# A change to a kernel

A Trainium2 kernel in raw Bass. Each change is traced through the code before it is run; then its result is given, and at the end why.

## The inputs

From the reference program:

~~~python
kernel_name = 'mk_flamingo_gated_d4_seqx_r8_77a752'
~~~

The reference program's inputs, by name, type and shape:

~~~text
x: float32 [2, 512, 128]
ctx_1024: float32 [2, 77, 128]
mask_BxS2_ff1: float32 [2, 77]
g_xattn: float32 [4]
g_ffn: float32 [4]
L0_xattn_hW: float32 [128, 128]
L0_xattn_hb: float32 [128]
L0_xattn_cW: float32 [128, 128]
L0_xattn_cb: float32 [128]
L0_xattn_qW: float32 [128, 128]
L0_xattn_qb: float32 [128]
L0_xattn_kW: float32 [128, 128]
L0_xattn_kb: float32 [128]
L0_xattn_vW: float32 [128, 128]
L0_xattn_vb: float32 [128]
L0_xattn_oW: float32 [128, 128]
L0_xattn_ob: float32 [128]
L0_ffn_w1: float32 [512, 128]
L0_ffn_b1: float32 [512]
L0_ffn_w2: float32 [128, 512]
L0_ffn_b2: float32 [128]
L1_xattn_fm_w: float32 [8, 8]
L1_xattn_fm_b: float32 [8]
L1_xattn_fc_w: float32 [128, 256]
L1_xattn_fc_b: float32 [128]
L1_ffn_router_w: float32 [8, 128]
L1_ffn_router_b: float32 [8]
L1_ffn_gate_w: float32 [8, 512, 128]
L1_ffn_up_w: float32 [8, 512, 128]
L1_ffn_down_w: float32 [8, 128, 512]
L2_xattn_W_q: float32 [128, 128]
L2_xattn_W_k: float32 [128, 128]
L2_xattn_W_v: float32 [128, 128]
L2_xattn_W_o: float32 [128, 128]
L2_xattn_b_o: float32 [128]
L2_ffn_router_w: float32 [8, 128]
L2_ffn_gate_w: float32 [8, 352, 128]
L2_ffn_up_w: float32 [8, 352, 128]
L2_ffn_down_w: float32 [8, 128, 352]
L3_xattn_wq: float32 [128, 128]
L3_xattn_wk: float32 [128, 128]
L3_xattn_wv: float32 [128, 128]
L3_xattn_ln_gamma: float32 [128]
L3_xattn_ln_beta: float32 [128]
L3_xattn_dense_w: float32 [128, 128]
L3_xattn_dense_b: float32 [128]
L3_ffn_w1: float32 [512, 128]
L3_ffn_b1: float32 [512]
L3_ffn_w2: float32 [128, 512]
L3_ffn_b2: float32 [128]
~~~

## The kernel

This version passes the check below. Parts that the changes do not touch are left out, as marked.

~~~python
from contextlib import ExitStack
import concourse.bass as bass
from concourse import mybir
ALU = mybir.AluOpType
ACT = mybir.ActivationFunctionType
AX = mybir.AxisListType
F32 = mybir.dt.float32
F16 = mybir.dt.float16
BF16 = mybir.dt.bfloat16
F8 = mybir.dt.float8e4
P = 128
D = 128
B, S, CTX = 2, 512, 77
TPB = S // P
NT = B * TPB
HEADS, HD = 16, 8
KEYS = HEADS * CTX
CHUNKS = -(-KEYS // P)
KEYS_PAD = CHUNKS * P
SPAN = 3
# ... lines 21 to 26 stand in the diff
def layout(parts):
    out, at = {}, 0
    for name, width in parts:
        out[name] = (at, width)
        at += width
    return out, at
PACKS = {
    "pack_a": [("ident", P), ("hW", D), ("qWT", D), ("cWT", D), ("kWT", D), ("vWT", D), ("oWT", D),
               ("ctxT", B * CTX), ("hb", 1), ("cb", 1), ("qb", 1), ("kb", 1), ("vb", 1)],
    "pack_b": [("w1T", 4 * D), ("w2T", 4 * D), ("b1", 4)],
# ... lines 37 to 49 stand in the diff
        sems = {}
        def sem(name):
            if name not in sems:
                sems[name] = ctx.enter_context(nc.semaphore(name))
            return sems[name]
        packed = {name: sb(name + "_sb", [P, LAYOUTS[name][1]]) for name in PACKS}
        def w(name):
            for pack, (at, _) in LAYOUTS.items():
                if name in at:
                    o, n = at[name]
                    return packed[pack][:, o:o + n]
            raise KeyError(name)
        rows = sb("rows", [P, ROW_LEN])
        def row(name):
            o, n = ROW_AT[name]
            return rows[:, o:o + n]
# ... lines 66 to 70 left out
        ident, ones = w("ident"), w("ones")
        ctxT = w("ctxT")
        tg = sb("tg", [P, 8])
        ring = [sb(f"x{i}", [P, NT, D]) for i in range(3)]
        xs = [ring[i % 3] for i in range(9)]
# ... lines 76 to 84 left out
        yT = sb("yT", [P, B, S])
        bank = [ctx.enter_context(nc.psum_tensor(f"bank{i}", [P, 512], F32)) for i in range(8)]
        arena = sb("arena", [P, 9728])
        at = [0]
        def region(shape, dt=F32, restart=False):
            if restart:
                at[0] = 0
            n = 1
            for m in shape[1:]:
                n *= m
            words = n * mybir.dt.size(dt) // 4
            ap = arena[0:shape[0], at[0]:at[0] + words]
            at[0] += words
            assert at[0] <= 9728
            if dt != F32:
                ap = ap.bitcast(dt)
            names = "abcd"[:len(shape) - 1]
            if len(shape) > 2:
                ap = ap.rearrange(f"p ({' '.join(names)}) -> p {' '.join(names)}", **dict(zip(names, shape[1:])))
            return ap
# ... lines 105 to 130 left out
        at[0] = B * 2 * S
        zv = region([CTX, B, D])
        v1 = region([CTX, B, HEADS, 17])
        v2 = region([CTX, B, HEADS, 9])
        kf = region([P, 2, B * CTX])
        k2T = region([P, B * CTX])
        qf = region([P, B, 2, S], restart=True)
        mx = sb("mx", [P, 2, HEADS])
        sh = region([P, 2, HEADS, CTX])
        pr = region([P, 2, KEYS_PAD])
        prT = region([P, 2, 2, KEYS_PAD], F16)
        recs = sb("recs", [P, 2, HEADS])
        on = sb("on", [P, 2, HEADS, 16])
        on2 = sb("on2", [P, 2, HEADS, 8])
# ... lines 145 to 160 stand in the diff
        rs3 = sb("rs3", [CTX, 2 * B])
        vaug = sb("vaug", [CTX, B, D + HEADS])
        kvb = sb("kvb", [P, B, D + HEADS])
        stq = sb("stq", [P, NT, 6])
        mvq = sb("mvq", [P, NT, 2])
        rsq = sb("rsq", [P, NT])
        q3 = region([P, NT, D], restart=True)
        q3T = region([P, B, S])
        z3 = sb("z3", [P, NT, HEADS])
        a3 = region([P, NT, D])
        a3T = region([P, B, S])
        o3 = region([P, NT, D])
        f1r = region([P, 4, D])
        f2r = region([P, 4 * D])
        kv3 = region([CTX, 2, B, D])
# ... lines 176 to 179 left out
        regroup = w("sel")[:, 0:HD * P]
# ... lines 181 to 190 left out
        h3 = region([P, 4, B, S], restart=True)
        h3b = region([P, 4, B, S], BF16)
        yq = region([P, B, S])
        yqb = region([P, B, S], BF16)
        hmx = sb("hmx", [P, 8])
        e3 = region([P, NT, D])
# ... lines 197 to 204 stand in the diff
            for b in range(B):
                sp.dma_start(xs[0][:, TPB * b:TPB * b + TPB, :],
                             x_in[b].rearrange("(t p) d -> p t d", p=P)).then_inc(sem(f"x_in{b}"), 16)
            sp.dma_start(rows[:, :], rows_in.partition_broadcast(P)).then_inc(sem("rows_in"), 16)
            for name in ("pack_b", "pack_c", "pack_d"):
                sp.dma_start(packed[name][:, :], packs[name]).then_inc(sem(name[-1] + "_in"), 16)
            sp.dma_start(g1_sb[:, :, :], gate1).then_inc(sem("g1_in"), 16)
            sp.dma_start(u1_sb[:, :, :], up1).then_inc(sem("u1_in"), 16)
# ... lines 213 to 222 stand in the diff
                             xs[8][:, TPB * b:TPB * b + TPB, :]).then_inc(sem("stored"), 16)
            sp.wait_ge(sem("stored"), 32)
        @block.gpsimd
        def _(pool):
# ... lines 227 to 231 left out
            def link(ins):
                chain[0] += 1
                ins.then_inc(sem("pool_chain"), 1)
                pool.wait_ge(sem("pool_chain"), chain[0])
            def rstds(out_, var, eps, done):
                n, m = out_.shape
                link(pool.tensor_tensor(out_, var, eps[0:n, 0:m], ALU.add))
                pool.tensor_tensor(out_, out_, mhalf[0:n, 0:m], ALU.pow).then_inc(sem(done), 1)
            def gated_bias(l, name, g):
                if l == 0:
                    pool.wait_ge(sem("rows_in"), 16)
                    pool.wait_ge(sem("tg"), 1)
                link(pool.tensor_scalar(tgb[:, :], row(name), tg[:, g:g + 1], None, ALU.mult))
                for b in range(B):
                    if l == 0:
                        pool.wait_ge(sem(f"x_in{b}"), 16)
                    else:
                        pool.wait_ge(sem("x_done"), B * (l - 1) + b + 1)
                    for t in range(TPB * b, TPB * b + TPB):
                        link(pool.tensor_tensor(xb[:, t, :], xs[l][:, t, :], tgb[:, :], ALU.add))
            def norm(l):
# ... lines 253 to 267 stand in the diff
            for k in range(2):
                for b in range(B):
                    pool.wait_ge(sem("q3_var"), B * k + b + 1)
# ... lines 271 to 281 left out
        def _(pe):
            def mm(o, l, r, start=True, stop=True):
                return pe.matmul(o, lhsT=l, rhs=r, start=start, stop=stop, skip_group_check=True)
            def norm_T(l):
                for b in range(B):
                    i = B * l + b
                    if i >= 1:
                        pe.wait_ge(sem("yT"), i)
# ... lines 290 to 295 left out
            def prep0():
                pe.wait_ge(sem("a_in"), 16)
                mm(bank[1][:, 0:D], w("hW"), w("qWT")).then_inc(sem("prep0_ps"), 1)
                mm(bank[1][:, D:D + 1], w("qWT"), w("hb")).then_inc(sem("prep0_ps"), 1)
                mm(bank[2][:, 0:B * CTX], w("cWT"), ctxT).then_inc(sem("prep0_ps"), 1)
                pe.wait_ge(sem("cT"), 1)
                mm(bank[3][:, 0:B * CTX], w("kWT"), cT[:, :]).then_inc(sem("prep0_ps"), 1)
# ... lines 303 to 305 left out
            def att0():
                pe.wait_ge(sem("prep0"), 4)
                for b in range(B):
                    pe.wait_ge(sem("yT"), b + 1)
                    mm(bank[5 + b][:, :], wqc[:, :], yT[:, b, :]).then_inc(sem("q0_ps"), 1)
# ... lines 311 to 321 left out
                for b in range(B):
                    pe.wait_ge(sem("pT0"), b + 1)
                    mm(bank[5 + b][:, :], v0[:, b, :], pT0[:, b, :]).then_inc(sem("o0_ps"), 1)
# ... lines 325 to 329 left out
            def ffn0():
                pe.wait_ge(sem("b_in"), 16)
                for b in range(B):
                    pe.wait_ge(sem("yT"), B + b + 1)
# ... lines 334 to 350 left out
            def prep1():
# ... lines 352 to 354 left out
                for g in range(2):
                    mm(bank[5][:, g * 256:g * 256 + B * CTX], bdg[:, g, :, :, :].rearrange("p h s e -> p (h s e)"), ctxT).then_inc(sem("kf_ps"), 1)
# ... lines 357 to 369 left out
            def prep2():
# ... lines 371 to 373 left out
                mm(bank[5][:, 0:B * CTX], w("Wk"), ctxT).then_inc(sem("k2_ps"), 1)
# ... lines 375 to 386 left out
            def head_att(k):
# ... lines 388 to 391 left out
                def queries(b):
                    l = 2 + 2 * k
                    pe.wait_ge(sem("yT"), B * l + b + 1)
                    if k == 0:
                        for g in range(2):
# ... lines 397 to 400 left out
                            mm(bank[1 + g][:, :], bdg[:, g, :, :, :].rearrange("p h s e -> p (h s e)"), yT[:, b, :]).then_inc(sem("qf_ps"), 1)
                    else:
# ... lines 403 to 406 left out
                        mm(bank[1][:, :], w("Wq"), yT[:, b, :]).then_inc(sem("qf_ps"), 1)
# ... lines 408 to 468 left out
                for t in range(NT + 2):
# ... lines 470 to 475 left out
                    if t >= 2:
                        projection(t - 2)
                    if 1 <= t <= NT:
# ... lines 479 to 488 stand in the diff
                    if b == 0:
                        pe.wait_ge(sem("x_done"), B * l)
# ... lines 491 to 530 stand in the diff
                    for b in range(B):
                        ins = mm(bank[5][0:CTX, (2 * j + b) * D:(2 * j + b + 1) * D],
                                 ctxT[:, b * CTX:(b + 1) * CTX], w(name))
                ins.then_inc(sem("kv3_ps"), 1)
                pe.wait_ge(sem("kvn"), 1)
                for b in range(B):
                    ins = mm(bank[6][:, b * 256:b * 256 + D + HEADS], kvn[:, 0, b, :], vaug[:, b, :])
# ... lines 538 to 545 left out
            def att3():
                l = 6
                for b in range(B):
                    pe.wait_ge(sem("yT"), B * l + b + 1)
# ... lines 550 to 560 left out
                for b in range(B):
# ... lines 562 to 566 left out
                    if b == 0:
                        pe.wait_ge(sem("regroup_in"), 16)
# ... lines 569 to 580 left out
            def spread_max(n):
                pe.wait_ge(sem("gm"), n + 1)
                pe.transpose(bank[7][0:1, 0:P], gm[:, n:n + 1], ident).then_inc(sem("gmT_ps"), 1)
                pe.wait_ge(sem("gmr"), n + 1)
                mm(bank[7][:, P:P + 1], ones[0:1, :], gmr[0:1, n:n + 1]).then_inc(sem("gmb_ps"), 1)
            def ffn3():
                spread_max(0)
                pe.wait_ge(sem("fqT"), 1)
                for b in range(B):
                    pe.wait_ge(sem("yqb"), b + 1)
                    for c in range(4):
# ... lines 592 to 595 left out
                        mm(bank[1 + c][:, :], f1qT[:, c, :], yqb[:, b, :]).then_inc(sem("h3_ps"), 1)
                spread_max(1)
                for n in range(2):
                    pe.wait_ge(sem("rowd"), n + 1)
                    mm(bank[0][:, n * P:n * P + P], ones, rowd[:, n, :]).then_inc(sem("rowb_ps"), 1)
# ... lines 601 to 628 left out
        def _(act):
            def norm_T(l):
                for b in range(B):
                    i = B * l + b
                    act.wait_ge(sem("yT_ps"), i + 1)
                    act.activation(yT[:, b, :], bank[0][:, :], ACT.Copy).then_inc(sem("yT"), 1)
            def prep0():
# ... lines 636 to 638 left out
                act.activation(wqc[:, :], bank[1][:, 0:D], ACT.Copy).then_inc(sem("prep0"), 1)
# ... lines 640 to 643 left out
                act.activation(v0[:, :, :], bank[4][0:CTX, 0:B * D].rearrange("p (b d) -> p b d", b=B),
                               ACT.Copy).then_inc(sem("prep0"), 1)
            def gates():
                act.wait_ge(sem("rows_in"), 16)
                act.activation(tg[:, :], rows[:, 0:8], ACT.Tanh).then_inc(sem("tg"), 1)
            def att0():
# ... lines 650 to 657 left out
                for b in range(B):
                    act.wait_ge(sem("pT0_ps"), b + 1)
                    act.activation(pT0[:, b, :], bank[3 + b][0:CTX, :], ACT.Copy).then_inc(sem("pT0"), 1)
# ... lines 661 to 680 left out
            def prep2():
                act.wait_ge(sem("k2_ps"), 1)
                act.activation(k2T[:, :], bank[5][:, 0:B * CTX], ACT.Copy).then_inc(sem("k2"), 1)
                for b in range(B):
                    act.wait_ge(sem("v2_ps"), B)
                    act.activation(v2[:, b, :, 0:8],
                                   bank[6][0:CTX, b * D:b * D + D].rearrange("p (h e) -> p h e", h=HEADS),
                                   ACT.Copy).then_inc(sem("v2"), 1)
            def head_att(k):
# ... lines 690 to 696 left out
                else:
                    for b in range(B):
                        act.wait_ge(sem("qf_ps"), 2 * B + b + 1)
                        act.activation(qf[:, b, 0, :], bank[1][:, :], ACT.Copy).then_inc(sem("qf"), 1)
                scale = float(D if k == 0 else HD) ** -0.5
                def probs(t, j):
                    i = NT * k + t
# ... lines 704 to 709 stand in the diff
                    act.activation(pr[:, t % 2, h0 * CTX:h1 * CTX], sh[:, t % 2, h0:h1, :]
                                   .rearrange("p h k -> p (h k)"), ACT.Exp, scale=scale).then_inc(sem("pr"), 1)
                def turned(t, j):
                    i = NT * k + t
# ... lines 714 to 717 left out
                    act.activation(prT[:, t % 2, 0, c0 * P:c1 * P], bank[2 + j][:, 0:(c1 - c0) * P], ACT.Copy)\
                        .then_inc(sem("prT"), 1)
                def out_T(t):
# ... lines 721 to 724 left out
                    act.activation(onT[:, t % 2, 0:nh * P], bank[1][:, 0:nh * P], ACT.Copy).then_inc(sem("onT"), 1)
                for t in range(NT + 2):
                    if t >= 2:
                        out_T(t - 2)
                    for j in range(3):
                        if t < NT:
                            probs(t, j)
# ... lines 732 to 765 stand in the diff
                    .then_inc(sem("kv3"), 1)
                act.wait_ge(sem("fqT_ps"), 1)
                b7 = bank[7][:, :].bitcast(BF16)
                act.activation(f1qT[:, :, :].rearrange("p c d -> p (c d)"), b7[:, 0:4 * P], ACT.Copy)
                act.activation(f2qT[:, :, :].rearrange("p c d -> p (c d)"), b7[:, 4 * P:8 * P], ACT.Copy)\
                    .then_inc(sem("fqT"), 1)
            def att3():
                for b in range(B):
                    act.wait_ge(sem("q3T_ps"), b + 1)
                    act.activation(q3T[:, b, :], bank[3 + b][:, :], ACT.Copy).then_inc(sem("q3T"), 1)
                for b in range(B):
                    act.wait_ge(sem("spread_used"), TPB * (b + 1))
                    act.activation(a3T[:, b, :], bank[3 + b][:, :], ACT.Copy).then_inc(sem("a3T"), 1)
# ... lines 779 to 812 left out
        def _(dve):
            chain = [0]
            def link(ins):
                chain[0] += 1
                ins.then_inc(sem("dve_chain"), 1)
                dve.wait_ge(sem("dve_chain"), chain[0])
            def tt(o, a, b, op):
                return dve.tensor_tensor(o, a, b, op)
            def tiles(b):
                return slice(TPB * b, TPB * b + TPB)
            def over(ap, n):
                return ap.unsqueeze(2).to_broadcast([ap.shape[0], ap.shape[1], n])
            def along(ap, n):
                return ap.unsqueeze(1).to_broadcast([ap.shape[0], n, ap.shape[1]])
            def norm(l):
                for b in range(B):
                    if l == 0:
                        dve.wait_ge(sem(f"x_in{b}"), 16)
# ... lines 831 to 838 left out
                for b in range(B):
                    dve.wait_ge(sem("ln_rstd"), B * l + b + 1)
                    for t in range(TPB * b, TPB * b + TPB):
                        dve.tensor_scalar(y[:, t, :], xs[l][:, t, :], mv[:, t, 0:1], rstd[:, t:t + 1],
                                          ALU.subtract, ALU.mult).then_inc(sem("y"), 1)
            def att0():
                for b in range(B):
# ... lines 846 to 848 left out
                    tt(s0[:, b, :, :], s_ps, over(m0[:, tiles(b)], CTX), ALU.subtract).then_inc(sem("s0"), 1)
# ... lines 850 to 855 left out
                for b in range(B):
                    dve.wait_ge(sem("o0_ps"), b + 1)
                    dve.scalar_tensor_tensor(oq0[:, b, :], bank[5 + b][:, :], w("vb"), qT0[:, b, :], ALU.add,
                                             ALU.add).then_inc(sem("oq0"), 1)
                for b in range(B):
                    dve.wait_ge(sem("a0_ps"), b + 1)
                    dve.wait_ge(sem("pool_chain"), POOL_LINKS[0][b])
                    dve.scalar_tensor_tensor(xs[1][:, tiles(b), :], bank[1 + b][:, :]
                                             .rearrange("p (t d) -> p t d", t=TPB), tg[:, 0:1],
                                             xb[:, tiles(b), :], ALU.mult, ALU.add).then_inc(sem("x_done"), 1)
            def ffn0():
                link(dve.tensor_copy(b2q[:, :], row("b2")))
                for b in range(B):
# ... lines 869 to 871 left out
                    dve.scalar_tensor_tensor(xs[2][:, tiles(b), :], o16[:, tiles(b), :], tg[:, 4:5],
                                             xs[1][:, tiles(b), :], ALU.mult, ALU.add).then_inc(sem("x_done"), 1)
            def prep1():
# ... lines 875 to 880 left out
                for pm in range(2):
                    src = bd[:, :, :].rearrange("p (g h) e -> p g h e", g=2)
# ... lines 883 to 892 left out
                for g in range(2):
                    dve.wait_ge(sem("kf"), g + 1)
                    for b in range(B):
                        tt(kblk1[:, b, 8 * g:8 * g + 8, :], along(kf[:, g, b * CTX:(b + 1) * CTX], 8),
                           over(w("mask16"), CTX), ALU.mult).then_inc(sem("kblk"), 1)
                for b in range(B):
                    dve.wait_ge(sem("vb1_ps"), b + 1)
                    full = vfull[:, :, 0:17]
# ... lines 901 to 904 left out
                    tt(lo, full, hi, ALU.subtract).then_inc(sem("vb1"), 1)
            def prep2():
                dve.wait_ge(sem("k2"), 1)
                for b in range(B):
                    tt(kblk2[:, b, :, :], along(k2T[:, b * CTX:(b + 1) * CTX], HEADS),
                       over(w("mask8"), CTX), ALU.mult).then_inc(sem("kblk"), 1)
                for b in range(B):
                    dve.wait_ge(sem("vb2_ps"), b + 1)
                    full = vfull[:, :, 0:9]
# ... lines 914 to 917 left out
                    tt(lo, full, hi, ALU.subtract).then_inc(sem("vb2"), 1)
            def head_att(k):
# ... lines 920 to 941 left out
                def add(t):
                    i = NT * k + t
                    dve.wait_ge(sem("ha_ps"), i + 1)
                    if t % TPB == 0:
                        dve.wait_ge(sem("pool_chain"), POOL_LINKS[l][t // TPB])
                    ins = dve.scalar_tensor_tensor(xs[l + 1][:, t, :], bank[1][:, 2 * P:3 * P], tg[:, 1 + k:2 + k],
                                                   xb[:, t, :], ALU.mult, ALU.add)
                    ins.then_inc(sem("x_tile"), 1)
                    if t % TPB == TPB - 1:
                        dve.wait_ge(sem("x_tile"), i + 1)
                        dve.tensor_copy(junk[:, 0:1], xs[l + 1][:, t, 0:1]).then_inc(sem("x_done"), 1)
                def low(t):
                    i = NT * k + t
                    for j, (c0, c1) in enumerate(((0, 4), (4, 8), (8, CHUNKS))):
# ... lines 956 to 958 left out
                        tt(prT[:, t % 2, 1, c0 * P:c1 * P], bank[2 + j][:, 0:(c1 - c0) * P],
                           prT[:, t % 2, 0, c0 * P:c1 * P], ALU.subtract).then_inc(sem("prT_lo"), 1)
                for t in range(NT + 2):
# ... lines 962 to 965 left out
                    if t >= 2:
                        add(t - 2)
                    if 1 <= t <= NT:
                        normalise(t - 1)
            def first_of(b, one, value, masked):
                s = tiles(b)
                link(tt(one[:, s, :], masked, over(value, 8), ALU.is_equal))
                link(tt(rank[:, s, :], one[:, s, :], along(w("earliest"), TPB), ALU.mult))
                link(dve.tensor_reduce(rmax[:, s], rank[:, s, :], AX.X, ALU.max))
# ... lines 975 to 992 stand in the diff
                        link(dve.tensor_scalar(rank[:, s, :], one1[:, s, :], -3.0e38, None, ALU.mult))
# ... lines 994 to 1034 stand in the diff
                for n in range(4):
                    ins = dve.bn_stats(st3[:, n, :], flat[:, n, :])
                link(ins)
                for n in range(4):
                    ins = dve.bn_aggr(mv3[:, n, :], st3[:, n, :])
                ins.then_inc(sem("c3_var"), 1)
                link(dve.tensor_reduce(sw[:, 0:4], w("fw1").rearrange("p (c d) -> p c d", c=4), AX.X, ALU.max,
                                       apply_absolute_value=True))
                link(dve.tensor_reduce(sw[:, 4:5], w("fw2"), AX.X, ALU.max, apply_absolute_value=True))
                link(dve.tensor_scalar(sw[:, :], sw[:, :], 1e-8, 1.0 / 127.0, ALU.max, ALU.mult))
                link(dve.reciprocal(isw[:, :], sw[:, :]))
                for c in range(4):
                    ins = dve.tensor_scalar(f1r[:, c, :], w("fw1")[:, c * D:c * D + D], isw[:, c:c + 1], ROUND,
                                            ALU.mult, ALU.add)
                link(dve.tensor_scalar(f2r[:, :], w("fw2"), isw[:, 4:5], ROUND, ALU.mult, ALU.add))
# ... lines 1050 to 1090 left out
            def att3():
# ... lines 1092 to 1118 left out
                for b in range(B):
# ... lines 1120 to 1137 left out
                    dve.scalar_tensor_tensor(xs[7][:, tiles(b), :], d, tg[:, 3:4], xs[6][:, tiles(b), :],
                                             ALU.mult, ALU.add).then_inc(sem("x_done"), 1)
            def spread_max(n, col):
                dve.wait_ge(sem("gmT_ps"), n + 1)
                dve.tensor_reduce(gmr[0:1, n:n + 1], bank[7][0:1, 0:P], AX.X, ALU.max).then_inc(sem("gmr"), 1)
# ... lines 1143 to 1145 left out
            def ffn3():
                for b in range(B):
                    dve.wait_ge(sem("yT"), B * 7 + b + 1)
                dve.tensor_reduce(gm[:, 0:1], yT[:, :, :], AX.XY, ALU.max).then_inc(sem("gm"), 1)
# ... lines 1150 to 1164 left out
                dve.tensor_reduce(gm[:, 1:2], hmx[:, :], AX.X, ALU.max).then_inc(sem("gm"), 1)
# ... lines 1166 to 1181 left out
                for b in range(B):
# ... lines 1183 to 1187 left out
                    dve.scalar_tensor_tensor(xs[8][:, tiles(b), :], d, tg[:, 7:8], xs[7][:, tiles(b), :],
                                             ALU.mult, ALU.add).then_inc(sem("x_done"), 1)
# ... lines 1190 to 1192 left out
            dve.wait_ge(sem("tg"), 1)
            dve.wait_ge(sem("rows_in"), 16)
# ... lines 1195 to 1212 left out
def kernel(**inputs):
# ... lines 1214 to 1232 left out
    parts = {
        "ident": np.eye(P, dtype=np.float32), "hW": a["L0_xattn_hW"], "qWT": a["L0_xattn_qW"].T,
        "cWT": a["L0_xattn_cW"].T, "kWT": a["L0_xattn_kW"].T, "vWT": a["L0_xattn_vW"].T, "oWT": a["L0_xattn_oW"].T,
        "ctxT": a["ctx_1024"].reshape(B * CTX, D).T,
# ... lines 1237 to 1239 left out
        "mask8": (p[:, None] // HD == np.arange(HEADS)).astype(np.float32),
        "mask16": (p[:, None] // 16 == np.arange(8)).astype(np.float32),
        "fm": np.tile(a["L1_xattn_fm_w"].T, (HEADS, 1)), "fmb": np.tile(a["L1_xattn_fm_b"], HEADS)[:, None],
        "sign": np.where(p // HD % 2 == 0, 1.0, -1.0).astype(np.float32)[:, None],
        "fcT": chunks(a["L1_xattn_fc_w"].T), "vmask": vmask.reshape(P, -1), "r1T": a["L1_ffn_router_w"].T,
        "sel": sel.astype(np.float32), "Wk": a["L2_xattn_W_k"], "Wv": a["L2_xattn_W_v"],
        "Wq": a["L2_xattn_W_q"], "Wo": a["L2_xattn_W_o"], "r2T": a["L2_ffn_router_w"].T,
# ... lines 1247 to 1252 stand in the diff
              for name, spec in PACKS.items()}
    row_parts = {"gx": a["g_xattn"], "gf": a["g_ffn"], "ob": a["L0_xattn_ob"], "b2": a["L0_ffn_b2"],
                 "fmb_row": np.tile(a["L1_xattn_fm_b"], HEADS), "fcb": a["L1_xattn_fc_b"], "r1b": a["L1_ffn_router_b"],
                 "bo": a["L2_xattn_b_o"], "gamma": a["L3_xattn_ln_gamma"], "beta": a["L3_xattn_ln_beta"],
                 "db": a["L3_xattn_dense_b"]}
    arrays["rows_in"] = np.concatenate([row_parts[n] for n, _ in ROWS])
    arrays["x_in"] = a["x"]
    def by_input(m):
        return np.ascontiguousarray(m.transpose(2, 0, 1))
    def by_hidden(m):
        e, d, f = m.shape
        n = -(-f // P)
        full = np.zeros((e, n * P, d), m.dtype)
        full[:, :f] = m.transpose(0, 2, 1)
        return np.ascontiguousarray(full.reshape(e, n, P, d).transpose(2, 0, 1, 3))
    arrays["gate1"], arrays["up1"] = by_input(a["L1_ffn_gate_w"]), by_input(a["L1_ffn_up_w"])
    arrays["down1"] = by_hidden(a["L1_ffn_down_w"])
    arrays["gate2"], arrays["up2"] = by_input(a["L2_ffn_gate_w"]), by_input(a["L2_ffn_up_w"])
    arrays["down2"] = by_hidden(a["L2_ffn_down_w"])
    arrays["regroup"] = np.ascontiguousarray(
        ((p[:, None, None] % 16 == p[None, None, :] // HD) & (np.arange(HD)[None, :, None] == p[None, None, :] % HD))
        .astype(np.float32).reshape(P, HD * P))
# ... lines 1275 to 1281 stand in the diff
~~~

## The check

Each version is built for the chip and then run in the instruction-level simulator with its race detector on. The run must end, and the outputs must be finite and agree with the reference within bounds. A version can fail by a data race, a semaphore race, a deadlock, NaN or inf, wrong values, a read of memory that it has not written, or a refusal by the build. The simulator fills memory that was never written with NaN and refuses most reads of bytes that still belong to an earlier tile.

## Change 1, to the kernel above

~~~diff
--- before.py
+++ after.py
@@ -21,6 +21,9 @@
 BANK_HEADS = ((0, 6), (6, 11), (11, 16))
 E1, F1 = 8, 512
 E2, F2 = 8, 352
+TOKENS = B * S
+TILES1 = 2 * TOKENS // P + E1 - 1
+TILES2 = TOKENS // P + E2 - 1
 ROUND = 12582912.0
 def first_head(c):
     return min(c * P // CTX, HEADS - SPAN)
@@ -37,13 +40,14 @@
     "pack_c": [("mask8", HEADS), ("mask16", 8), ("fm", HD), ("fmb", 1), ("sign", 1), ("fcT", 2 * D),
                ("vmask", CHUNKS * SPAN), ("r1T", E1), ("sel", KEYS_PAD), ("Wk", D), ("Wv", D)],
     "pack_d": [("Wq", D), ("Wo", D), ("r2T", E2), ("wq", D), ("wk", D), ("wv", D), ("dw", D), ("em", B),
-               ("fw1", 4 * D), ("fw2", 4 * D), ("fb1", 4), ("fb2", 1), ("ones", P), ("earliest", E1)],
+               ("fw1", 4 * D), ("fw2", 4 * D), ("fb1", 4), ("fb2", 1), ("ones", P), ("earliest", E1), ("before", P),
+               ("below", E1 * E1), ("tile_at", TILES1)],
 }
 LAYOUTS = {name: layout(parts) for name, parts in PACKS.items()}
 ROWS = [("gx", 4), ("gf", 4), ("ob", D), ("b2", D), ("fmb_row", D), ("fcb", D), ("r1b", E1), ("bo", D),
         ("gamma", D), ("beta", D), ("db", D)]
 ROW_AT, ROW_LEN = layout(ROWS)
-def build(nc, x_in, packs, rows_in, gate1, up1, down1, gate2, up2, down2, regroup_in, out):
+def build(nc, x_in, packs, rows_in, gate1, up1, down1, gate2, up2, down2, regroup_in, routed, results, out):
     with ExitStack() as ctx:
         def sb(name, shape, dt=F32):
             return ctx.enter_context(nc.sbuf_tensor(name, shape, dt))
@@ -145,16 +149,32 @@
         onT = sb("onT", [P, 2, 2 * D])
         lg = sb("lg", [P, NT, 8])
         top = sb("top", [P, NT, 2])
-        one1 = sb("one1", [P, NT, 8])
-        one2 = sb("one2", [P, NT, 8])
+        one = sb("one", [P, 2, NT, 8])
+        picked = sb("picked", [P, NT, 8], BF16)
         rank = sb("rank", [P, NT, 8])
         rmax = sb("rmax", [P, NT])
         gap = sb("gap", [P, NT])
         gts = sb("gts", [P, NT, 2])
-        wts = sb("wts", [P, NT, 8])
+        beforeb = sb("beforeb", [P, P], BF16)
+        onesb = sb("onesb", [P, P], BF16)
+        ntiles = sb("ntiles", [P, E1])
+        base = sb("base", [P, E1])
+        slotf = sb("slotf", [P, 2 * NT])
+        slot = sb("slot", [P, 2 * NT], mybir.dt.uint32)
+        experts = sb("experts", [1, TILES1])
+        tile_expert = sb("tile_expert", [1, TILES1], mybir.dt.int32)
+        pile = region([P, E1, E1], restart=True)
+        place = region([P, NT, 8])
+        chosen = region([P, 2, NT, 8])
+        past = region([1, TILES1, E1])
         sg = region([P, 2, F1], restart=True)
         hh = region([P, 2, F1])
         hT = region([P, 2, F1])
+        xsl = region([P, 2, D])
+        xslT = region([P, 2, D])
+        ysl = region([P, 2, D])
+        got = arena[:, 0:2 * NT * D].rearrange("p (j t d) -> p j t d", j=2, t=NT)
+        zeros = arena[:, 9728 - 8 * D:9728].rearrange("p (t d) -> p t d", t=8)
         d2_sb = d1_sb[:, :, 0:3, :]
         st3 = sb("st3", [CTX, 2 * B, 6])
         mv3 = sb("mv3", [CTX, 2 * B, 2])
@@ -197,8 +217,15 @@
         rowd = region([P, 2, P])
         rowb = region([P, 2, P])
         block = ctx.enter_context(nc.Block())
-        def tile3(name, n):
-            return row(name).unsqueeze(1)
+        def steps(eng, n, depth, ahead, step):
+            first = depth + (n - ahead - depth) % 2
+            for s in range(first):
+                step(s, s // 2, s % 2, s)
+            with eng.Fori(0, (n - ahead - first) // 2) as m:
+                for j in (first, first + 1):
+                    step(m * 2 + j, m + j // 2, j % 2, n - ahead - 1)
+            for s in range(n - ahead, n + depth):
+                step(s, s // 2, s % 2, s)
         @block.sync
         def _(sp):
             sp.dma_start(packed["pack_a"][:, :], packs["pack_a"]).then_inc(sem("a_in"), 16)
@@ -213,10 +240,29 @@
             sp.dma_start(d1_sb[:, :, :, :], down1).then_inc(sem("d1_in"), 16)
             sp.dma_start(g2_sb[:, :, :], gate2).then_inc(sem("g2_in"), 16)
             sp.dma_start(u2_sb[:, :, :], up2).then_inc(sem("u2_in"), 16)
+            sp.wait_ge(sem("zeros"), 1)
+            for t0 in range(0, TILES1, 8):
+                n = min(8, TILES1 - t0)
+                sp.dma_start(routed[t0 * P:(t0 + n) * P, :].rearrange("(t p) d -> p t d", p=P),
+                             zeros[:, 0:n, :]).then_inc(sem("zeroed"), 16)
             sp.wait_ge(sem("vb2_ps"), B)
             sp.dma_start(regroup, regroup_in).then_inc(sem("regroup_in"), 16)
-            sp.wait_ge(sem("moe1_down"), NT * E1)
+            def moe(k, n):
+                sp.wait_ge(sem("scattered"), 16 * 2 * NT if k == 0 else 16 * 3 * NT)
+                def step(s, half, odd, at):
+                    if at < n:
+                        if at >= 2:
+                            sp.wait_ge(sem(f"xT_ps{k}"), s - 1)
+                        sp.dma_start(xsl[:, odd, :], routed[bass.ds(s * P, P), :]).then_inc(sem(f"xsl{k}{odd}"), 16)
+                    if at >= 5:
+                        sp.wait_ge(sem(f"ysl{k}"), s - 4)
+                        sp.dma_start(results[bass.ds((s - 5) * P, P), :], ysl[:, 1 - odd, :])\
+                            .then_inc(sem(f"res{k}{1 - odd}"), 16)
+                steps(sp, n, 5, 0, step)
+            moe(0, TILES1)
+            sp.wait_ge(sem("moe1_down"), TILES1)
             sp.dma_start(d2_sb, down2).then_inc(sem("d2_in"), 16)
+            moe(1, TILES2)
             for b in range(B):
                 sp.wait_ge(sem("x_done"), 7 * B + b + 1)
                 sp.dma_start(out[b].rearrange("(t p) d -> p t d", p=P),
@@ -253,15 +299,34 @@
                 for b in range(B):
                     pool.wait_ge(sem("ln_var"), B * l + b + 1)
                     rstds(rstd[:, TPB * b:TPB * b + TPB], mv[:, TPB * b:TPB * b + TPB, 1], eps5, "ln_rstd")
+            def moe(k):
+                n = TILES1 if k == 0 else TILES2
+                if k == 0:
+                    pool.wait_ge(sem("zeroed"), 16 * -(-TILES1 // 8))
+                pool.wait_ge(sem("slot"), k + 1)
+                for j in range(2 - k):
+                    for t in range(NT):
+                        pool.indirect_dma_start(routed, bass.IndirectOffsetOnAxis(ap=slot[:, j * NT + t:j * NT + t + 1], axis=0),
+                                                y[:, t, :], None).then_inc(sem("scattered"), 16)
+                pool.wait_ge(sem(f"res{k}0"), 16 * ((n + 1) // 2))
+                pool.wait_ge(sem(f"res{k}1"), 16 * (n // 2))
+                for t in range(NT):
+                    for j in range(2 - k):
+                        pool.indirect_dma_start(got[:, j, t, :], None, results,
+                                                bass.IndirectOffsetOnAxis(ap=slot[:, j * NT + t:j * NT + t + 1], axis=0))\
+                            .then_inc(sem(f"got{t // 2}"), 16)
+            pool.memset(zeros[:, :, :], 0.0).then_inc(sem("zeros"), 1)
             norm(0)
             gated_bias(0, "ob", 0)
             norm(1)
             norm(2)
             gated_bias(2, "fcb", 1)
             norm(3)
+            moe(0)
             norm(4)
             gated_bias(4, "bo", 2)
             norm(5)
+            moe(1)
             pool.wait_ge(sem("c3_var"), 1)
             rstds(rs3[:, :], mv3[:, :, 1], eps6, "c3_rstd")
             norm(6)
@@ -479,10 +544,9 @@
                         products(t - 1)
             def moe(k):
                 l = 3 + 2 * k
-                F, E = (F1, E1) if k == 0 else (F2, E2)
+                F, n = (F1, TILES1) if k == 0 else (F2, TILES2)
                 gw, uw, dw = (g1_sb, u1_sb, d1_sb) if k == 0 else (g2_sb, u2_sb, d2_sb)
                 FC = -(-F // P)
-                N = NT * E
                 rw = w("r1T") if k == 0 else w("r2T")
                 for b in range(B):
                     pe.wait_ge(sem("yT"), B * l + b + 1)
@@ -491,40 +555,63 @@
                     for t in range(TPB):
                         ins = mm(bank[2 + b][:, t * 8:t * 8 + 8], yT[:, b, t * P:t * P + P], rw)
                     ins.then_inc(sem("lg_ps"), 1)
-                pe.wait_ge(sem("lg"), 2 * k + 2)
+                pe.wait_ge(sem("picked"), B * (k + 1))
+                pe.wait_ge(sem("bf_consts"), 2)
+                flat = picked[:, :, :].rearrange("p t e -> p (t e)")
+                mm(bank[2][:, 0:NT * 8], beforeb[:, :], flat, stop=False)
+                for s in range(1, NT):
+                    mm(bank[2][:, s * 8:NT * 8], onesb[:, :], flat[:, 0:(NT - s) * 8], start=False, stop=False)
+                for t in range(NT):
+                    ins = mm(bank[2][:, NT * 8:NT * 8 + 8], onesb[:, :], picked[:, t, :], start=False, stop=t == NT - 1)
+                ins.then_inc(sem("rank_ps"), 1)
                 for name in (("g1_in", "u1_in", "d1_in") if k == 0 else ("g2_in", "u2_in", "d2_in")):
                     pe.wait_ge(sem(name), 16)
-                def gate_up(i):
-                    t, e = divmod(i, E)
-                    if i >= 2:
-                        pe.wait_ge(sem(f"hh{k}"), i - 1)
-                    q = yT[:, t // TPB, (t % TPB) * P:(t % TPB) * P + P]
-                    mm(bank[4 + 2 * (i % 2)][:, 0:F], q, gw[:, e, :]).then_inc(sem(f"gate_ps{k}"), 1)
-                    mm(bank[5 + 2 * (i % 2)][:, 0:F], q, uw[:, e, :]).then_inc(sem(f"up_ps{k}"), 1)
-                def turn(i):
-                    pe.wait_ge(sem(f"hh{k}"), i + 1)
-                    if i >= 2:
-                        pe.wait_ge(sem(f"hT{k}"), i - 1)
+                pe.wait_ge(sem("tile_expert"), k + 1)
+                def expert(s):
+                    return pe.value_load(tile_expert[0:1, bass.ds(s, 1)], min_val=0, max_val=7)
+                def tile_T(s, half, odd, at):
+                    pe.wait_ge(sem(f"xsl{k}{odd}"), half * 16 + 16)
+                    if at >= 1:
+                        pe.wait_ge(sem(f"xslT{k}"), s)
+                    pe.transpose(bank[0][:, 0:P], xsl[:, odd, :], ident).then_inc(sem(f"xT_ps{k}"), 1)
+                def gate_up(s, odd, at):
+                    pe.wait_ge(sem(f"xslT{k}"), s + 1)
+                    if at >= 2:
+                        pe.wait_ge(sem(f"hh{k}"), s - 1)
+                    e = expert(s)
+                    for j, (m, done) in enumerate(((gw, "gate_ps"), (uw, "up_ps"))):
+                        mm(bank[4 + 2 * odd + j][:, 0:F], xslT[:, odd, :],
+                           m[:, bass.ds(e, 1), :].rearrange("p a f -> p (a f)")).then_inc(sem(f"{done}{k}"), 1)
+                def turn(s, odd, at):
+                    pe.wait_ge(sem(f"hh{k}"), s + 1)
+                    if at >= 2:
+                        pe.wait_ge(sem(f"hT{k}"), s - 1)
                     for c in range(FC):
-                        n = min(P, F - c * P)
-                        ins = pe.transpose(bank[2 + i % 2][0:n, c * P:c * P + P], hh[:, i % 2, c * P:c * P + n], ident)
+                        m = min(P, F - c * P)
+                        ins = pe.transpose(bank[2 + odd][0:m, c * P:c * P + P], hh[:, odd, c * P:c * P + m], ident)
                     ins.then_inc(sem(f"hT_ps{k}"), 1)
-                def down(i):
-                    pe.wait_ge(sem(f"hT{k}"), i + 1)
-                    if i >= 2:
-                        pe.wait_ge(sem(f"acc{k}"), i - 1)
+                def down(s, odd, at):
+                    pe.wait_ge(sem(f"hT{k}"), s + 1)
+                    if at >= 1:
+                        pe.wait_ge(sem(f"ysl{k}"), s)
+                    e = expert(s)
                     for c in range(FC):
-                        n = min(P, F - c * P)
-                        ins = mm(bank[i % 2][:, 0:D], hT[0:n, i % 2, c * P:c * P + P], dw[0:n, i % E, c, :],
+                        m = min(P, F - c * P)
+                        ins = mm(bank[1][:, 0:D], hT[0:m, odd, c * P:c * P + P],
+                                 dw[0:m, bass.ds(e, 1), c, :].rearrange("p a d -> p (a d)"),
                                  start=c == 0, stop=c == FC - 1)
                     ins.then_inc(sem(f"moe{k + 1}_down"), 1)
-                for i in range(N + 2):
-                    if i < N:
-                        gate_up(i)
-                    if 1 <= i <= N:
-                        turn(i - 1)
-                    if i >= 2:
-                        down(i - 2)
+                def step(s, half, odd, at):
+                    if at < n:
+                        gate_up(s, odd, at)
+                    if at + 1 < n:
+                        tile_T(s + 1, half + odd, 1 - odd, at + 1)
+                    if 1 <= at <= n:
+                        turn(s - 1, 1 - odd, at - 1)
+                    if at >= 2:
+                        down(s - 2, odd, at - 2)
+                tile_T(0, 0, 0, 0)
+                steps(pe, n, 2, 1, step)
             def prep3():
                 pe.wait_ge(sem("d_in"), 16)
                 for j, name in enumerate(("wk", "wv")):
@@ -704,6 +791,7 @@
                     if j == 0 and t >= 2:
                         act.wait_ge(sem("prT_ps"), 3 * (i - 2) + 3)
                     elif j == 0 and t == 0:
+                        act.wait_ge(sem("zeroed"), 16 * -(-TILES1 // 8))
                         act.wait_ge(sem("pr_pad"), 1)
                     h0, h1 = BANK_HEADS[j]
                     act.wait_ge(sem("sh"), 3 * i + j + 1)
@@ -732,34 +820,42 @@
                         if 1 <= t <= NT:
                             turned(t - 1, j)
             def moe(k):
-                F, E = (F1, E1) if k == 0 else (F2, E2)
+                F, n = (F1, TILES1) if k == 0 else (F2, TILES2)
                 FC = -(-F // P)
                 if k == 0:
                     for b in range(B):
                         act.wait_ge(sem("gap"), b + 1)
                         act.activation(gts[:, TPB * b:TPB * b + TPB, 1], gap[:, TPB * b:TPB * b + TPB], ACT.Exp)\
                             .then_inc(sem("gexp"), 1)
-                N = NT * E
-                def gate(i):
-                    act.wait_ge(sem(f"gate_ps{k}"), i + 1)
-                    if i >= 2:
-                        act.wait_ge(sem(f"hh{k}"), i - 1)
-                    act.activation(sg[:, i % 2, 0:F], bank[4 + 2 * (i % 2)][:, 0:F], ACT.Silu).then_inc(sem(f"sg{k}"), 1)
-                def turn(i):
-                    act.wait_ge(sem(f"hT_ps{k}"), i + 1)
-                    if i >= 2:
-                        act.wait_ge(sem(f"moe{k + 1}_down"), i - 1)
+                def tile_T(s, odd, at):
+                    act.wait_ge(sem(f"xT_ps{k}"), s + 1)
+                    if at >= 2:
+                        act.wait_ge(sem(f"up_ps{k}"), s - 1)
+                    act.activation(xslT[:, odd, :], bank[0][:, 0:P], ACT.Copy).then_inc(sem(f"xslT{k}"), 1)
+                def gate(s, odd, at):
+                    act.wait_ge(sem(f"gate_ps{k}"), s + 1)
+                    if at >= 2:
+                        act.wait_ge(sem(f"hh{k}"), s - 1)
+                    act.activation(sg[:, odd, 0:F], bank[4 + 2 * odd][:, 0:F], ACT.Silu).then_inc(sem(f"sg{k}"), 1)
+                def turn(s, odd, at):
+                    act.wait_ge(sem(f"hT_ps{k}"), s + 1)
+                    if at >= 2:
+                        act.wait_ge(sem(f"moe{k + 1}_down"), s - 1)
                     full = F // P
-                    ins = act.activation(hT[:, i % 2, 0:full * P], bank[2 + i % 2][:, 0:full * P], ACT.Copy)
+                    ins = act.activation(hT[:, odd, 0:full * P], bank[2 + odd][:, 0:full * P], ACT.Copy)
                     if FC > full:
-                        ins = act.activation(hT[0:F - full * P, i % 2, full * P:FC * P],
-                                             bank[2 + i % 2][0:F - full * P, full * P:FC * P], ACT.Copy)
+                        ins = act.activation(hT[0:F - full * P, odd, full * P:FC * P],
+                                             bank[2 + odd][0:F - full * P, full * P:FC * P], ACT.Copy)
                     ins.then_inc(sem(f"hT{k}"), 1)
-                for i in range(N + 1):
-                    if i < N:
-                        gate(i)
-                    if i >= 1:
-                        turn(i - 1)
+                def step(s, half, odd, at):
+                    if at < n:
+                        gate(s, odd, at)
+                    if at + 1 < n:
+                        tile_T(s + 1, 1 - odd, at + 1)
+                    if 1 <= at <= n:
+                        turn(s - 1, 1 - odd, at - 1)
+                tile_T(0, 0, 0)
+                steps(act, n, 2, 1, step)
             def prep3():
                 act.wait_ge(sem("kv3_ps"), 1)
                 act.activation(kv3[:, :, :, :].rearrange("p j b d -> p (j b d)"), bank[5][0:CTX, :], ACT.Copy)\
@@ -975,18 +1071,21 @@
                 link(tt(one[:, s, :], rank[:, s, :], over(rmax[:, s], 8), ALU.is_equal))
             def moe(k):
                 l = 3 + 2 * k
-                F, E = (F1, E1) if k == 0 else (F2, E2)
+                F, n = (F1, TILES1) if k == 0 else (F2, TILES2)
+                J = 2 - k
                 dve.wait_ge(sem("d_in"), 16)
+                if k == 0:
+                    dve.tensor_copy(beforeb[:, :], w("before")).then_inc(sem("bf_consts"), 1)
+                    dve.tensor_copy(onesb[:, :], ones).then_inc(sem("bf_consts"), 1)
                 for b in range(B):
                     s = tiles(b)
+                    one1, one2 = one[:, 0], one[:, 1]
                     dve.wait_ge(sem("lg_ps"), B * k + b + 1)
                     lg_ps = bank[2 + b][:, 0:TPB * 8].rearrange("p (t e) -> p t e", e=8)
                     if k == 0:
-                        ins = tt(lg[:, s, :], lg_ps, along(row("r1b"), TPB), ALU.add)
+                        link(tt(lg[:, s, :], lg_ps, along(row("r1b"), TPB), ALU.add))
                     else:
-                        ins = dve.tensor_copy(lg[:, s, :], lg_ps)
-                    ins.then_inc(sem("lg"), 1)
-                    dve.wait_ge(sem("lg"), 2 * k + b + 1)
+                        link(dve.tensor_copy(lg[:, s, :], lg_ps))
                     link(dve.tensor_reduce(top[:, s, 0], lg[:, s, :], AX.X, ALU.max))
                     first_of(b, one1, top[:, s, 0], lg[:, s, :])
                     if k == 0:
@@ -994,41 +1093,63 @@
                         link(tt(lg[:, s, :], lg[:, s, :], rank[:, s, :], ALU.add))
                         link(dve.tensor_reduce(top[:, s, 1], lg[:, s, :], AX.X, ALU.max))
                         first_of(b, one2, top[:, s, 1], lg[:, s, :])
+                        tt(picked[:, s, :], one1[:, s, :], one2[:, s, :], ALU.add).then_inc(sem("picked"), 1)
                         tt(gap[:, s], top[:, s, 1], top[:, s, 0], ALU.subtract).then_inc(sem("gap"), 1)
-                        dve.wait_ge(sem("gexp"), b + 1)
-                        link(dve.tensor_scalar(gap[:, s], gts[:, s, 1], 1.0, None, ALU.add))
-                        link(dve.reciprocal(gts[:, s, 0], gap[:, s]))
-                        link(dve.tensor_scalar(gts[:, s, 0], gts[:, s, 0], tg[:, 5:6], None, ALU.mult))
-                        link(tt(gts[:, s, 1], gts[:, s, 1], gts[:, s, 0], ALU.mult))
-                        link(tt(wts[:, s, :], one1[:, s, :], over(gts[:, s, 0], 8), ALU.mult))
-                        link(tt(one2[:, s, :], one2[:, s, :], over(gts[:, s, 1], 8), ALU.mult))
-                        link(tt(wts[:, s, :], wts[:, s, :], one2[:, s, :], ALU.add))
                     else:
-                        link(dve.tensor_scalar(wts[:, s, :], one1[:, s, :], tg[:, 6:7], None, ALU.mult))
-                N = NT * E
-                def hidden(i):
-                    dve.wait_ge(sem(f"sg{k}"), i + 1)
-                    dve.wait_ge(sem(f"up_ps{k}"), i + 1)
-                    if i >= 2:
-                        dve.wait_ge(sem(f"hT_ps{k}"), i - 1)
-                    tt(hh[:, i % 2, 0:F], sg[:, i % 2, 0:F], bank[5 + 2 * (i % 2)][:, 0:F], ALU.mult)\
+                        dve.tensor_copy(picked[:, s, :], one1[:, s, :]).then_inc(sem("picked"), 1)
+                dve.wait_ge(sem("rank_ps"), k + 1)
+                link(dve.tensor_scalar(ntiles[:, :], bank[2][:, NT * 8:NT * 8 + 8], 1.0 / P, (P - 1) / (2.0 * P),
+                                       ALU.mult, ALU.add))
+                link(dve.tensor_scalar(ntiles[:, :], ntiles[:, :], ROUND, ROUND, ALU.add, ALU.subtract))
+                below = w("below").rearrange("p (e f) -> p e f", e=E1)
+                link(tt(pile[:, :, :], along(ntiles[:, :], E1), below, ALU.mult))
+                link(dve.tensor_reduce(base[:, :], pile[:, :, :], AX.X, ALU.add))
+                link(tt(place[:, :, :], bank[2][:, 0:NT * 8].rearrange("p (t e) -> p t e", e=8), along(base[:, :], NT), ALU.add))
+                for j in range(J):
+                    ins = tt(chosen[:, j, :, :], one[:, j, :, :], place[:, :, :], ALU.mult)
+                link(ins)
+                link(dve.tensor_reduce(slotf[:, 0:J * NT], chosen[:, 0:J, :, :].rearrange("p j t e -> p (j t) e"),
+                                       AX.X, ALU.add))
+                dve.tensor_copy(slot[:, 0:J * NT], slotf[:, 0:J * NT]).then_inc(sem("slot"), 1)
+                link(tt(past[:, 0:n, :], over(w("tile_at")[0:1, 0:n], E1), along(base[0:1, :], n), ALU.is_ge))
+                link(dve.tensor_reduce(experts[:, 0:n], past[:, 0:n, :], AX.X, ALU.add))
+                dve.tensor_scalar(tile_expert[:, 0:n], experts[:, 0:n], -1.0, None, ALU.add)\
+                    .then_inc(sem("tile_expert"), 1)
+                if k == 0:
+                    dve.wait_ge(sem("gexp"), B)
+                    link(dve.tensor_scalar(gap[:, :], gts[:, :, 1], 1.0, None, ALU.add))
+                    link(dve.reciprocal(gts[:, :, 0], gap[:, :]))
+                    link(dve.tensor_scalar(gts[:, :, 0], gts[:, :, 0], tg[:, 5:6], None, ALU.mult))
+                    link(tt(gts[:, :, 1], gts[:, :, 1], gts[:, :, 0], ALU.mult))
+                def hidden(s, odd, at):
+                    dve.wait_ge(sem(f"sg{k}"), s + 1)
+                    dve.wait_ge(sem(f"up_ps{k}"), s + 1)
+                    if at >= 2:
+                        dve.wait_ge(sem(f"hT_ps{k}"), s - 1)
+                    tt(hh[:, odd, 0:F], sg[:, odd, 0:F], bank[5 + 2 * odd][:, 0:F], ALU.mult)\
                         .then_inc(sem(f"hh{k}"), 1)
-                def add(i):
-                    t, e = divmod(i, E)
-                    dve.wait_ge(sem(f"moe{k + 1}_down"), i + 1)
-                    src = xs[l] if e == 0 else xs[l + 1]
-                    if i:
-                        dve.wait_ge(sem(f"acc{k}"), i)
-                    dve.scalar_tensor_tensor(xs[l + 1][:, t, :], bank[i % 2][:, 0:D], wts[:, t, e:e + 1],
-                                             src[:, t, :], ALU.mult, ALU.add).then_inc(sem(f"acc{k}"), 1)
-                    if i % (TPB * E) == TPB * E - 1:
-                        dve.wait_ge(sem(f"acc{k}"), i + 1)
+                def result(s, half, odd, at):
+                    dve.wait_ge(sem(f"moe{k + 1}_down"), s + 1)
+                    if at >= 2:
+                        dve.wait_ge(sem(f"res{k}{odd}"), half * 16)
+                    dve.tensor_copy(ysl[:, odd, :], bank[1][:, 0:D]).then_inc(sem(f"ysl{k}"), 1)
+                def step(s, half, odd, at):
+                    if at < n:
+                        hidden(s, odd, at)
+                    if at >= 2:
+                        result(s - 2, half - 1, odd, at - 2)
+                steps(dve, n, 2, 0, step)
+                for t in range(NT):
+                    if t % 2 == 0:
+                        dve.wait_ge(sem(f"got{t // 2}"), 64 if k == 0 else 96)
+                    g = gts[:, t, 0:1] if k == 0 else tg[:, 6:7]
+                    link(dve.scalar_tensor_tensor(xs[l + 1][:, t, :], got[:, 0, t, :], g, xs[l][:, t, :],
+                                                  ALU.mult, ALU.add))
+                    if k == 0:
+                        link(dve.scalar_tensor_tensor(xs[l + 1][:, t, :], got[:, 1, t, :], gts[:, t, 1:2],
+                                                      xs[l + 1][:, t, :], ALU.mult, ALU.add))
+                    if t % TPB == TPB - 1:
                         dve.tensor_copy(junk[:, 0:1], xs[l + 1][:, t, 0:1]).then_inc(sem("x_done"), 1)
-                for i in range(N + 2):
-                    if i < N:
-                        hidden(i)
-                    if i >= 2:
-                        add(i - 2)
             def prep3():
                 dve.wait_ge(sem("kv3"), 1)
                 flat = kv3[:, :, :, :].rearrange("p j b d -> p (j b) d")
@@ -1247,6 +1368,9 @@
         "wq": a["L3_xattn_wq"], "wk": a["L3_xattn_wk"], "wv": a["L3_xattn_wv"], "dw": a["L3_xattn_dense_w"],
         "em": pad(a["mask_BxS2_ff1"].T), "fw1": chunks(a["L3_ffn_w1"]), "fw2": a["L3_ffn_w2"],
         "fb1": cols(a["L3_ffn_b1"]), "fb2": cols(a["L3_ffn_b2"]), "ones": np.ones((P, P), np.float32),
+        "before": (p[:, None] < p).astype(np.float32),
+        "below": np.tile((P * np.tril(np.ones((E1, E1), np.float32), -1)).reshape(-1), (P, 1)),
+        "tile_at": np.tile(np.arange(TILES1, dtype=np.float32) * P, (P, 1)),
         "earliest": np.tile(np.arange(E1, 0, -1, dtype=np.float32), (P, 1)),
     }
     arrays = {name: np.ascontiguousarray(np.concatenate([parts[n] for n, _ in spec], axis=1))
@@ -1275,7 +1399,9 @@
     nc = bacc.Bacc("TRN2", target_bir_lowering=False, num_devices=1)
     dram = {n: nc.dram_tensor(n, v.shape, mybir.dt.from_np(v.dtype), kind="ExternalInput").ap()
             for n, v in arrays.items()}
+    routed = nc.dram_tensor("routed", (TILES1 * P, D), F32).ap()
+    results = nc.dram_tensor("results", (TILES1 * P, D), F32).ap()
     out = nc.dram_tensor("out", (B, S, D), F32, kind="ExternalOutput").ap()
     build(nc, dram["x_in"], {n: dram[n] for n in PACKS}, dram["rows_in"], dram["gate1"], dram["up1"],
-          dram["down1"], dram["gate2"], dram["up2"], dram["down2"], dram["regroup"], out)
+          dram["down1"], dram["gate2"], dram["up2"], dram["down2"], dram["regroup"], routed, results, out)
     return run_bass_kernel_spmd(nc, [arrays], core_ids=[0]).results[0]["out"]
~~~

### Trace

1. Hunks in order.
- Constants: TOKENS=1024, TILES1=16+7=23, TILES2=8+7=15.
- pack_d gains `before`, `below`, `tile_at`. `build` gains DRAM `routed` and `results`.
- Buffers: `one`, `picked`, `beforeb`, `onesb`, `ntiles`, `base`, `slot`, `tile_expert` are new. Arena views are `pile`, `place`, `chosen`, `past`, `xsl`, `xslT`, `ysl`, `got`, `zeros`. `wts` goes.
- `steps` replaces `tile3` and builds the `Fori` loops.
- SP: three zeroing DMAs, `moe(0)`, the `moe1_down` count, `moe(1)`.
- Pool: memset of `zeros`, scatters and gathers.
- PE: rank matmuls in bank 2, transposes in bank 0, down in bank 1, dynamic expert.
- ACT: `zeroed` wait, `tile_T`, `gate`, `turn`.
- DVE: slot arithmetic, `hidden`, `result`, final combine.
- Host: three constant tables and two DRAM tensors.

2. Arena, in words. `qf` 0-2048, `sh` to 4512, `pr` (2*1280) to 7072, `prT` to 9632. `zeros` is 8704-9728, so it meets only `prT` among these. ACT writes `prT` first, and `act.wait_ge(sem("zeroed"), 16 * -(-TILES1 // 8))` waits 48 = 3 DMAs before the first `probs`. The DVE low half follows ACT's half. Layer-0 regions in lines 105-130 are left out, so their distance from 8704 cannot be checked.

3. MoE views: `pile` 0-64, `place` to 128, `chosen` to 256, `past` to 440. Then `sg` 0-1024, `hh` to 2048, `hT` to 3072, `xsl` to 3328, `xslT` to 3584, `ysl` to 3840. Could `sg` overwrite `past` early? PE starts gates only after `tile_expert`, which follows the linked reads. `got` 0-2048 covers `sg` and `hh`, but Pool waits for every `res`, hence after all hidden work. The pads of `pr` (5744-5792, 7024-7072) are untouched for the second attention.

4. Does `k2T` (3444-3598) collide with `ysl`, and can SP block? SP waits `vb2_ps` before `moe(0)`. If PE `prep2` ran after PE `moe(0)`, the tile loads would never be issued. The call order is in omitted lines. `v1`, `v2`, `kf` and `k2T` lie side by side, and the old SP placed this wait before `moe1_down`. Both point to `prep2` running before attention 0, but no printed line settles it. This stays a residual risk.

5. Rank arithmetic. `before[k,m]=k<m` as lhsT gives the count of earlier tokens in a tile; shifts s=1..7 add whole earlier tiles. The first matmul has start set and clears bank 2's bits; columns 64-71 then receive start=False onto clear bits, so the first overwrites and seven add. That is the rule on PSUM in the Trainium skill. Logits in bank 2 are read before `picked` reaches 2(k+1).

6. Tile counts. c=0 gives 0.496 to 0, c=1 gives 0.504 to 1, c=128 gives 1.496 to 1, c=129 gives 1.504 to 2. The ROUND add then subtract goes through the engine's fp32 compute. `below[e,f]` is 128 for f<e, so `base` is a multiple of 128. The total is at most 23 tiles (15 for one choice). Slots are distinct, so no scatter index repeats. For an empty expert, bases tie and `is_ge` counts past it to the one that owns the tile. Trailing tiles give 7, within `max_val=7`.

7. `steps`. PE and ACT, n=23, ahead=1: first=2+(20%2)=2, ten trips cover 2..21, tail 22..24. n=15: first=2, six trips to 13, tail 14..16. DVE, ahead=0: first=3, loops 3..22 and 3..14. SP, depth 5: first=5, nine trips 5..22, tail 23..27. The parity of j equals that of s, and m+j//2 is s//2. In the first loop trip `at` is large, so guarded waits appear early: down(0) waits ysl 0, turn(1) waits hT 0, result(1) waits res 0. All are non-negative and harmless.

8. xsl slots. Tile 2's load waits `xT_ps` >= 1, so tile 0 is transposed. PE waits half*16+16 on its parity semaphore: tiles 0, 2, 4 give 16, 32, 48. The next same-parity load cannot be in flight before that wait, so increments do not mix. At tile 22 the wait is 192, twelve loads.

9. ysl slots. result(2) waits res0 >= 16 and result(3) waits res1 >= 16. SP stores tile s-5 after ysl >= s-4, onto parity 1-odd. Totals are 12 and 11 for n=23, 8 and 7 for n=15, matching Pool's waits. Can SP block? down(s-5) is at PE step s-3, needing xsl s-2, already issued. No cycle appears.

10. PSUM and operands. tile_T(s+1) waits xslT for the earlier bank-0 read. Down(s) waits ysl >= s for bank 1. gate_up(s) waits hh >= s-1, freeing banks 4-7. turn(0) writes bank 2 after hh >= 1, issued behind the linked reads of rank. `hT` on ACT waits moe_down >= s-1, `xslT` waits up_ps >= s-1, `hh` waits hT_ps >= s-1. No Pool operand is in PSUM.

11. DRAM. Scatters wait for zeroing, loads wait for 256 and then 384 on `scattered`, and gathers wait for all stores. `got{t//2}` gets 2*2*16=64, then 32 more to 96, exactly the waits. Unused rows are zeros or old finite activations, and every gathered row was stored. The second scatter follows DVE's second `slot`, behind all first gathers. `y` is rewritten only after the result chain, which includes `scattered`. Whether the detector judges unordered scatters by actual rows is not stated by the Trainium skill; the actual rows are disjoint.

12. DVE tail. `gexp` is waited at B after both `gap` increments, so ACT is never starved. The combine links each add; `x_done` still rises once per batch. `moe1_down` on SP is 23, equal to the down increments, before d2 overlays d1. The `acc` and `lg` increments and their visible waits disappear together. Pool's chain count is unchanged because the memset increments `zeros`.

13. Weighing. No printed line yields a fault. The riskiest access is the gather of `results`, closed by Pool's waits on `res{k}0` and `res{k}1` for all stores. The residual risks rank as the hidden `prep2` order (a hang), layer-0 arena overlap with `zeros` (a race), and builder treatment of the dynamic accesses. The forecast is a pass.

Verdict before the run: it passes the check (chance of passing: 73 in 100).

### Result

The version passed the check.

## Why change 1 passed

A near version failed with a data race:

~~~text
PsumBankConflict: PSUM bank conflict (core 0): PE WRITE(bank1) and the earlier DVE READ(bank1) both use PSUM bank 1, partitions 0-31, and nothing orders them: the earlier instruction is DVE instruction #295 and engine PE is only synchronized with DVE instructions through #294.
Prior Instruction I-3926 : DVE TensorCopy wait:S[moe1_down]>=1 out=[dt.float32@arena_set+3584:[[9728, 128], [1, 128]]] in=[dt.float32@bank1_set:[[512, 128], [1, 128]]]  update:S[ysl0]++1
[cut]
~~~

From that version to this one:

~~~diff
--- before.py
+++ after.py
@@ -224,5 +224,5 @@
             with eng.Fori(0, (n - ahead - first) // 2) as m:
                 for j in (first, first + 1):
-                    step(m * 2 + j, m + j // 2, j % 2, depth)
+                    step(m * 2 + j, m + j // 2, j % 2, n - ahead - 1)
             for s in range(n - ahead, n + depth):
                 step(s, s // 2, s % 2, s)
~~~

The easiest place to break is the loop body of `steps`. It is traced once but stands for every middle tile, so the `at` passed there decides which guarded waits exist at all. In `down`, `if at >= 1:` guards `pe.wait_ge(sem(f"ysl{k}"), s)`, and `step` calls it with `at - 2`.

The near version passed `depth`. On PE that is 2, so `down` got 0 and the wait vanished from the loop. The message shows this. The DVE copy waiting `moe1_down>=1` and updating `ysl0` is `result(0)`, reading bank 1. The PE write is likely `down(1)`. Before it, `turn(2)` waits `hh0` for 3, so PE knows DVE likely through `hidden(2)`, instruction #294, and not through #295.

This version passes `n - ahead - 1`. On PE that is 21 for 23 tiles and 13 for 15, so `down` gets 19 or 11 and the wait for `s` stands. The same value keeps `at < n` and `at + 1 < n` true, and the waits have register-based targets: `down(0)` waits for 0, `down(1)` for 1. On DVE, `result` likewise keeps its `res` wait.

The rule that an unordered PE write and DVE read may not share a bank is in the message, and the Trainium skill's PSUM page states it per bank and quadrant.

The trace in hindsight. Steps 7 and 10 decided it: the loop's `at` is large, so the guarded waits are present, and "Down(s) waits ysl >= s for bank 1" is the order the near version lacked. The recounts hold: 2..21 with tail 22..24 on PE, 3..22 on DVE, 5..22 on SP, `got` 64 then 96. Step 13 named the gather as the riskiest access; the near run points to bank 1 instead, which step 10 had closed. Steps 2 and 4 rested on left-out lines. The pass settles, for the simulator, the `prep2` order, the overlap with `zeros` and the unordered scatters of step 11. The chip was not run.

To carry over. When unrolled steps become a hardware loop whose body is traced once, check the stand-in index against every Python guard after each stage's offset, so that no wait the middle trips need is dropped.
